# A change to a kernel

A Trainium2 kernel in Tile. Each change is traced through the code before it is run; then its result is given, and at the end why.

## The inputs

From the reference program:

~~~python
kernel_name = 'mk_adj_ffn_d2_adj_256_772a80'
~~~

The reference program's inputs, by name, type and shape:

~~~text
x: float32 [3327, 256]
adj: int32 [3327, 3327]
L0_gnn_W1: float32 [256, 256]
L0_gnn_b1: float32 [256]
L0_gnn_W2: float32 [256, 256]
L0_gnn_b2: float32 [256]
L0_gnn_W3: float32 [256, 256]
L0_gnn_b3: float32 [256]
L0_gnn_a: float32 [2, 256]
L0_ffn_gate_w: float32 [256, 16]
L0_ffn_gate_b: float32 [16]
L0_ffn_w1: float32 [16, 256, 512]
L0_ffn_w2: float32 [16, 256, 512]
L0_ffn_w3: float32 [16, 512, 256]
L1_gnn_W: float32 [256, 256]
L1_gnn_a: float32 [512, 1]
L1_ffn_ln_w: float32 [256]
L1_ffn_ln_b: float32 [256]
L1_ffn_W: float32 [256, 256]
L1_ffn_b: float32 [256]
~~~

## The kernel

This version passes the check below. Parts that the changes do not touch are left out, as marked.

~~~python
from collections import deque
from contextlib import ExitStack
from functools import partial
from itertools import cycle
import concourse.bass as bass
import concourse.tile as tile
from concourse import mybir
from concourse.masks import make_identity
from concourse._compat import with_exitstack
F32 = mybir.dt.float32
I32 = mybir.dt.int32
BF16 = mybir.dt.bfloat16
FP8 = mybir.dt.float8e4
AF = mybir.ActivationFunctionType
ALU = mybir.AluOpType
AX = mybir.AxisListType
PSUM = bass.MemoryType.PSUM
P = 128
ALPHA = 0.2
EPS = 1e-5
N_STEPS = 30
S = 100.0
G = 4
MOST = 6
@with_exitstack
def gat_moe_gat_recurrent_ffn(ctx: ExitStack, tc: tile.TileContext, a: dict, out: bass.AP):
    nc = tc.nc
    N, D = a["x"].shape
    KD = D // P
    NT = (N + P - 1) // P
    NP = NT * P
    PAIRS = NT // 2
    REST = N - 2 * P * (PAIRS - 1)
    assert NT % 2 == 0 and N == NP - 1
    E = a["gate_w"].shape[1]
    HID = a["w1"].shape[2]
    FH = HID // P
    assert D == 2 * P and KD == 2
    groups = [range(t, min(t + G, NT)) for t in range(0, NT, G)]
    groups0 = [range(0, 4), range(4, 10), range(10, 16), range(16, 22), range(22, 26)]
    groups1 = [range(max(t - 2, 0), t + 2) for t in range(0, NT, G)]
    groups2 = [range(t, min(t + 3, NT)) for t in range(0, NT, 3)]
    assert groups0[-1][-1] == NT - 1
    def rows(t):
        return P if t < NT - 2 else (REST + 1 - t % 2) // 2
    def spread(n):
        cut = n - n % 16
        return [r for r in ((0, cut), (cut, n)) if r[0] < r[1]]
    def every_partition(ap, n):
        return bass.AP(tensor=ap.tensor, offset=ap.offset, ap=[[0, P], [1, n]])
    const = ctx.enter_context(tc.tile_pool(name="const", bufs=1))
    small = ctx.enter_context(tc.tile_pool(name="small", bufs=4))
    state = ctx.enter_context(tc.tile_pool(name="state", bufs=1))
    x = state.tile([P, NT, D], F32, name="x")
    nc.vector.memset(x[:, NT - 1, :], 0.0)
    if REST < P:
        nc.vector.memset(x[:, NT - 2, :], 0.0)
    def move_pairs(dram, tile, c0, c1, into_dram):
        def move(dst, src):
            nc.sync.dma_start(*((dst, src) if into_dram else (src, dst)))
        full = min(c1, PAIRS - 1)
        if full > c0:
            move(
                dram[c0 * 2 * P : full * 2 * P, :].rearrange("(t p b) d -> p t (b d)", p=P, b=2),
                tile[:, : 2 * (full - c0), :].rearrange("p (t b) d -> p t (b d)", b=2),
            )
        if c1 == PAIRS:
            base, last = (PAIRS - 1) * 2 * P, 2 * (PAIRS - 1 - c0)
            for r0, r1 in spread(REST // 2):
                move(
                    dram[base + 2 * r0 : base + 2 * r1, :].rearrange("(p b) d -> p (b d)", b=2),
                    tile[r0:r1, last : last + 2, :].rearrange("p b d -> p (b d)"),
                )
            if REST % 2:
                move(dram[base + REST - 1 : base + REST, :], tile[REST // 2 : REST // 2 + 1, last, :])
    for ts in groups:
        move_pairs(a["x"], x[:, ts[0] : ts[-1] + 1, :], ts[0] // 2, (ts[-1] + 1) // 2, False)
    ident = const.tile([P, P], F32, name="ident")
    make_identity(nc, ident)
    neg_half = const.tile([P, MOST], F32, name="neg_half")
    nc.vector.memset(neg_half, -0.5)
    real = const.tile([P, 1], F32, name="real")
    nc.gpsimd.iota(
        real, pattern=[[0, 1]], base=rows(NT - 1), channel_multiplier=-1, allow_small_or_imprecise_dtypes=True
    )
    nc.vector.tensor_scalar(real, real, 0.0, None, op0=ALU.is_gt)
    def inverse(src, scale=1.0):
        n = len(src)
        mv = small.tile([P, MOST, 2], F32, name="mv")
        for j in range(n):
            st = small.tile([P, 6], F32, name="st")
            nc.vector.bn_stats(st, src[j])
            nc.vector.bn_aggr(mv[:, j, :], st)
        ve = small.tile([P, MOST], F32, name="ve")
        nc.vector.tensor_scalar(ve[:, :n], mv[:, :n, 1], EPS, 1.0 / scale**2, op0=ALU.add, op1=ALU.mult)
        r = small.tile([P, MOST], F32, name="rstd")
        power = nc.gpsimd.tensor_tensor(r[:, :n], ve[:, :n], neg_half[:, :n], ALU.pow)
        return r, mv, power.ins
    def normalized(src, dst, scale=1.0):
        r, mv, power = inverse(src, scale)
        for j in range(len(src)):
            nc.vector.tensor_scalar(
                dst[j], src[j], mv[:, j, 0:1], r[:, j : j + 1], op0=ALU.subtract, op1=ALU.mult
            )
        return power
    def without_mean(wv, n_out, ones, p):
        for k in range(KD):
            nc.tensor.matmul(p[:, :n_out], lhsT=ones, rhs=wv[:, k, :], start=(k == 0), stop=(k == KD - 1))
        for k in range(KD):
            nc.vector.scalar_tensor_tensor(
                wv[:, k, :], p[:, :n_out], -1.0 / D, wv[:, k, :], op0=ALU.mult, op1=ALU.add
            )
    def turned(two, work, ps):
        pt = ps.tile([P, 2, KD, P], F32, name="bank")
        hT = work.tile([P, 2, KD, P], F32, name="hT")
        for j in range(2):
            for k in range(KD):
                nc.tensor.transpose(pt[:, j, k, :], two[:, j, k * P : (k + 1) * P], ident)
        nc.scalar.copy(hT, pt)
        return hT
    def project(groups, wv, n_out, finish, work, ps, ps_p, aside, raw=True):
        pending = None
        def products(hT, t, r):
            for j in range(2):
                p = ps_p()
                for k in range(KD):
                    nc.tensor.matmul(
                        p[:, :n_out], lhsT=hT[:, j, k, :], rhs=wv[:, k, :], start=(k == 0), stop=(k == KD - 1)
                    )
                finish(t + j, p, *([r[:, j : j + 1]] if raw else []))
        for ts in groups:
            n = len(ts)
            tiles = [x[:, t, :] for t in ts]
            if raw:
                r, _, power = inverse(tiles)
            else:
                xn = work.tile([P, G, D], F32, name="xn")
                power = normalized(tiles, [xn[:, j, :] for j in range(n)])
            aside(ts, power)
            for j0 in range(0, n, 2):
                hT = turned(x[:, ts[j0] : ts[j0] + 2, :] if raw else xn[:, j0 : j0 + 2, :], work, ps)
                if pending:
                    products(*pending)
                pending = hT, ts[j0], r[:, j0 : j0 + 2] if raw else None
        products(*pending)
    class Scores:
        def __init__(self, pool, heads, s=None):
            self.s = pool.tile([P, NT, 2, heads], F32, name="s") if s is None else s
            self.row = pool.tile([P, NT, heads], F32, name="row")
            self.full = pool.tile([P, NT, heads], F32, name="full")
            self.part = pool.tile([P, NT, heads], F32, name="part")
            self.minus = pool.tile([P, NT, heads], F32, name="minus")
        def finish(self, t0, t1):
            nc.scalar.activation(self.full[:, t0:t1], self.s[:, t0:t1, 1], AF.Exp)
            nc.scalar.activation(self.part[:, t0:t1], self.s[:, t0:t1, 1], AF.Exp, scale=ALPHA)
            nc.scalar.activation(self.row[:, t0:t1], self.s[:, t0:t1, 0], AF.Exp, scale=1.0 - ALPHA)
            nc.vector.tensor_scalar(self.minus[:, t0:t1], self.part[:, t0:t1], -1.0, None, op0=ALU.mult)
    quick = []
    def attend(sc, wh, heads, row_groups, per_bank, finish, finished, pools, later, spread, leave=False):
        work, rows_p, ps_r, ps_o = pools
        W = wh.shape[3]
        most = max(len(ts) for ts in row_groups)
        parts = [(ts, h) for ts in row_groups for h in range(heads)]
        queue, by_dma, room = spread
        factors = dram.tile([NT * heads, P], F32, name=f"factors{heads}")
        def put_factors():
            p = ps_r.tile([P, 512], F32, name="bank")[: NT * heads, :P]
            nc.tensor.transpose(p, sc.row.rearrange("p t h -> p (t h)"), ident)
            lines = room()[: NT * heads, :P]
            nc.vector.tensor_copy(lines, p)
            queue.dma_start(factors, lines)
        def row_factors(ts, h):
            rb = rows_p.tile([P, most * P], F32, name="rb")
            if parts.index((ts, h)) >= by_dma:
                here = factors[ts[0] * heads + h : ts[0] * heads + h + 1, :]
                queue.dma_start(
                    rb[:, : len(ts) * P].rearrange("p (c q) -> p c q", q=P),
                    bass.AP(tensor=here.tensor, offset=here.offset, ap=[[0, P], [heads * P, len(ts)], [1, P]]),
                )
                return rb
            for c0 in range(0, len(ts), 4):
                some = ts[c0 : c0 + 4]
                p = ps_r.tile([P, 4, P], F32, name="bank")
                for c, t in enumerate(some):
                    nc.tensor.matmul(
                        p[:, c, :], lhsT=sc.row[:, t, h : h + 1].to_broadcast([P, P]), rhs=ident,
                        start=True, stop=True,
                    )
                nc.scalar.copy(
                    rb[:, c0 * P : (c0 + len(some)) * P], p[:, : len(some), :].rearrange("p c q -> p (c q)")
                )
            return rb
        def close(ts, h, po):
            for c, t in enumerate(ts):
                pr = rows(t)
                r = small.tile([P, 1], F32, name="r")
                nc.vector.reciprocal(r[:pr], po[c][:pr, W - 1 : W])
                finish(t, pr, h, po[c][:pr, : W - 1], r[:pr])
                yield
            if h == heads - 1:
                yield from finished(ts)
        closing = iter(())
        following = row_factors(*parts[0])
        for k, (ts, h) in enumerate(parts):
            n = len(ts)
            rb = following
            acc = [ps_o.tile([P, 512], F32, name=f"acc{q}") for q in range((n + per_bank - 1) // per_bank)]
            po = [acc[c // per_bank][:, (c % per_bank) * W : (c % per_bank + 1) * W] for c in range(n)]
            for j in range(NT):
                if j == 2 and k == 0:
                    put_factors()
                if j == (4 if k + 1 >= by_dma else NT // 2) and k + 1 < len(parts):
                    following = row_factors(*parts[k + 1])
                e = work.tile([P, most * P], F32, name="e")
                nc.scalar.activation(
# ... lines 216 to 218 left out
                pT = work.tile([P, most * P], F32, name="pT")
                masked = nc.vector.scalar_tensor_tensor(
                    pT[:, : n * P], e[:, : n * P], sc.part[:, j, h : h + 1],
                    adjT[:, j // 2, ts[0] * P : (ts[-1] + 1) * P, j % 2], op0=ALU.add, op1=ALU.mult,
                )
                for c in range(n):
                    nc.tensor.matmul(
                        po[c], lhsT=pT[:, c * P : (c + 1) * P], rhs=wh[:, j, h, :],
                        start=(j == 0 and c % per_bank == 0), stop=(j == NT - 1),
                        skip_group_check=True,
                    )
                if j >= 2 and (next(closing, later) is later and later and later[0] in quick or later and j % 2 == 0):
                    later.popleft()(masked.ins)
            for _ in closing:
                pass
            while later and later[0] in quick:
                later.popleft()(None)
            closing = close(ts, h, po)
        if leave:
            return closing
        for _ in closing:
            pass
        while later:
            later.popleft()(None)
    graph = ctx.enter_context(tc.tile_pool(name="graph", bufs=1))
    adj_pairs = graph.tile([P, PAIRS, NP], BF16, name="adjT")
    adjT = adj_pairs.bitcast(FP8).rearrange("p c (i b) -> p c i b", b=2)
    def take_graph(ts, behind):
        b = in_bytes
        first, n = ts[0] * P, len(ts) * P
        pieces = [(0, n, N + 1)]
        if first + n == NP:
            pieces = [(0, n - 2, N + 1), (n - 2, n - 1, N)]
            nc.sync.dma_start(b[n - 2 : n, :], no_row.bitcast(FP8))
        for r0, r1, w in pieces:
            with tc.issue_after(behind):
                behind = nc.gpsimd.dma_start(
                    b[r0:r1, :w],
                    bass.AP(
                        tensor=a["adj"].tensor, offset=a["adj"].offset + (first + r0) * N, ap=[[N, r1 - r0], [1, w]]
                    ),
                ).ins
        pairs = b.bitcast(BF16)[:n].rearrange("(c p i) n -> c i p n", p=P, i=2)
        for c in range(len(ts) // 2):
            for i in range(2):
                t = ts[0] + 2 * c + i
                nc.sync.dma_start(adj_pairs[:, :, t * P : (t + 1) * P], pairs[c, i], transpose=True)
        return behind
    CAP = NT * P
    SLOTS = (2 * N - E) // P + E
    ALWAYS = (2 * N + E * P // 2) // P + 2
    dram = ctx.enter_context(tc.tile_pool(name="dram", bufs=1, space=bass.MemoryType.DRAM))
    lists = dram.tile([E * CAP, 2], F32, name="lists")
    table_x = dram.tile([NP, D], F32, name="table_x")
    given = dram.tile([2 * NP + SLOTS * P, D], F32, name="given")
    in_bytes = dram.tile([MOST * P, NP], FP8, name="in_bytes")
    no_row = dram.tile([2, NP // 4], F32, name="no_row")
    rec = ctx.enter_context(tc.tile_pool(name="rec", bufs=1))
    lw = rec.tile([P, KD], F32, name="lw")
    lb = rec.tile([P, KD], F32, name="lb")
    fb = rec.tile([P, D], F32, name="fb")
    ones_r = rec.tile([P, P], F32, name="ones_r")
    def layer1_parameters():
        for dst, src in (
            (wv1[:, :, 2:], a["gW"].rearrange("(k p) c -> p k c", p=P)),
            (va.rearrange("p s d -> p (s d)"), every_partition(a["ga"], 2 * D)),
            (fW, a["fWT"].rearrange("(k p) d -> p k d", p=P)),
            (lw, a["ln_w"]),
            (lb, a["ln_b"]),
            (fb, every_partition(a["fb"], D)),
        ):
            tc.keep_in_program_order(nc.scalar.dma_start(dst, src))
        nc.vector.memset(ones_r, 1.0)
    def score_vectors():
        for k in range(KD):
            for s in range(2):
                tc.keep_in_program_order(
                    nc.vector.scalar_tensor_tensor(
                        prod, wv1[:, k, 2:], 1.0, va[:, s, :], op0=ALU.mult, op1=ALU.mult,
                        accum_out=wv1[:, k, s : s + 1],
                    )
                )
    with ExitStack() as moe:
        route_p = moe.enter_context(tc.tile_pool(name="route", bufs=1))
        ones = route_p.tile([P, P], F32, name="ones")
        nc.vector.memset(ones, 1.0)
        before = route_p.tile([P, P], F32, name="before")
        part = route_p.tile([P, 1], F32, name="part")
        rank = route_p.tile([P, 1, E], F32, name="rank")
        region = route_p.tile([P, 1, E], F32, name="region")
        pair = route_p.tile([P, NT, 2, 2], F32, name="pair")
        seen = route_p.tile([P, NT + 1, E], F32, name="seen")
        nc.vector.memset(seen[:, 0, :], 0.0)
        gw = route_p.tile([P, KD, E], F32, name="gate_w")
        gb = route_p.tile([P, 1, E], F32, name="gate_b")
        H = 2
        C = D // H
        keep = moe.enter_context(tc.tile_pool(name="keep0", bufs=1))
        wh = keep.tile([P, NT, H, C + 1], F32, name="wh")
        sc = Scores(keep, H)
        ps = moe.enter_context(tc.tile_pool(name="ps0", bufs=4, space=PSUM))
        ps_o = moe.enter_context(tc.tile_pool(name="ps0o", bufs=2, space=PSUM))
        nc.vector.memset(wh[:, :, :, C : C + 1], 1.0)
        def bank():
            return ps.tile([P, 512], F32, name="bank")
        with ExitStack() as pre:
            work = pre.enter_context(tc.tile_pool(name="work0", bufs=2))
            hold = pre.enter_context(tc.tile_pool(name="hold0", bufs=1))
            zero = hold.tile([P, E * CAP * 2 // P], F32, name="zero")
# ... lines 328 to 332 left out
            def once(name, shape, src):
                t = hold.tile(shape, F32, name=name)
                nc.gpsimd.dma_start(t, src)
                return t
            w1 = once("gw1", [P, H, D], a["W1"].rearrange("(h c) d -> c h d", c=P))
            w2 = once("gw2", [P, H, D], a["W2"].rearrange("(h c) d -> c h d", c=P))
# ... lines 339 to 342 left out
            wv = hold.tile([P, KD, D + 2 * H], F32, name="wv")
# ... lines 344 to 353 left out
            shift = hold.tile([P, 2, H], F32, name="shift")
# ... lines 355 to 363 left out
            def split0(t, p):
                nc.vector.tensor_tensor(
                    wh[:, t, :, :C], p[:, :D].rearrange("p (h c) -> p h c", h=H),
                    b3.rearrange("p (h c) -> p h c", h=H), ALU.add,
                )
                nc.vector.tensor_tensor(
                    sc.s[:, t], p[:, D : D + 2 * H].rearrange("p (s h) -> p s h", h=H), shift, ALU.add
                )
                if t % G == G - 1 or t == NT - 1:
                    sc.finish(t - t % G, t + 1)
            behind = None
            def first_rows(ts, power):
                nonlocal behind
                behind = power
                if ts is groups[3]:
                    take_graph(groups0[0], behind)
# ... lines 380 to 384 left out
            nc.gpsimd.dma_start(gb[:, 0, :], every_partition(a["gate_b"], E))
            def numbers(dst, pattern, base, step):
                nc.gpsimd.iota(
                    dst, pattern=pattern, base=base, channel_multiplier=step, allow_small_or_imprecise_dtypes=True
                )
# ... lines 390 to 396 left out
            )
        def add_scaled(t, pr, h, po, r):
            xs = x[:pr, t, h * C : (h + 1) * C]
            nc.vector.scalar_tensor_tensor(xs, po, r, xs, op0=ALU.mult, op1=ALU.add)
        run = moe.enter_context(tc.tile_pool(name="edge0", bufs=3))
        rows_p = moe.enter_context(tc.tile_pool(name="rows0", bufs=2))
        gate = moe.enter_context(tc.tile_pool(name="gate", bufs=1))
        turn = moe.enter_context(tc.tile_pool(name="turn", bufs=2))
        def route(ts):
# ... lines 406 to 422 left out
            def wide(col):
                return col[:, :n, None].to_broadcast(whole)
            def gtile(name):
                return gate.tile([P, MOST, E], F32, name=name)[:, :n, :]
            def gcol(name):
                return gate.tile([P, MOST], F32, name=name)
            logit, one, two, tmp = gtile("logit"), gtile("one"), gtile("two"), gtile("tmp")
            nc.vector.tensor_tensor(logit, pg, gb.to_broadcast(whole), ALU.add)
            def best(hot, m, r):
                nc.vector.tensor_reduce(m[:, :n], logit, AX.X, ALU.max)
                nc.vector.tensor_tensor(hot, logit, wide(m), ALU.is_equal)
                nc.vector.tensor_tensor(hot, hot, rank.to_broadcast(whole), ALU.mult)
                nc.vector.tensor_reduce(r[:, :n], hot, AX.X, ALU.max)
                nc.vector.tensor_tensor(hot, hot, wide(r), ALU.is_equal)
# ... lines 437 to 457 left out
            at = gate.tile([P, 2, MOST], F32, name="at")
            ati = gate.tile([P, 2, MOST], I32, name="ati")
# ... lines 460 to 473 left out
            def list_tokens(j, t, s, behind):
# ... lines 475 to 480 left out
                if behind:
                    tc.add_manual_dep(
# ... lines 483 to 496 left out
                def piece(behind):
                    if next(pieces, pieces) is not pieces:
                        later.appendleft(piece)
                quick.append(piece)
                later.append(piece)
        FIRST = 16
        EARLY = groups0[2][-1] + 1
        assert EARLY < NT - 1 and (2 * P * EARLY - E * (P - 1)) / P >= FIRST
        SETS = 3
        BLOCKS = 4
        BLOCK = E * NT // BLOCKS
        assert BLOCK * BLOCKS == E * NT and BLOCK <= P
        hold = moe.enter_context(tc.tile_pool(name="hold1", bufs=1))
        table = hold.tile([1, 2, SLOTS], I32, name="table")
        used = hold.tile([1, 1], I32, name="used")
        which = hold.tile([P, SLOTS], I32, name="which")
        to = hold.tile([P, SLOTS], I32, name="to")
        weight = hold.tile([P, SLOTS], F32, name="weight")
        taken = hold.tile([E, 1], F32, name="taken")
        first_set = hold.tile([P, 3 * KD * HID], F32, name="first_set")
        row = gate.tile([P, MOST, D], F32, name="row")
        listed = row.rearrange("p j d -> p (j d)")[:BLOCK, : BLOCKS * P * 2]
        listed = listed.rearrange("c (b p k) -> c b p k", b=BLOCKS, k=2)
        begin = hold.tile([P, BLOCKS], F32, name="begin")
        numbers(begin, [[BLOCK * P, BLOCKS]], 0, P)
        two = rec.tile([P, 2, SLOTS], F32, name="prod")
        numbers(two[:, 0, :], [[1, SLOTS]], 0, 0)
        numbers(two[:, 1, :], [[P, SLOTS]], 2 * NP, 1)
        cnt = hold.tile([E, 6], F32, name="cnt")
        cnti = hold.tile([E, 1], I32, name="cnti")
        vec = hold.tile([E, 3], F32, name="vec")
        nc.vector.tensor_copy(vec[:, 0:1], part[:E])
        room_m = rec.tile([P, 2, SLOTS], F32, name="bb")
        room_r = rec.tile([P, 3, SLOTS], F32, name="fW")
        room_p = rec.tile([P, BLOCKS, SLOTS], F32, name="va")
        room_t = rec.tile([P, 2, SLOTS], F32, name="wc")
        def find_tiles(end, s0, n):
            here = slice(s0, s0 + n)
            nc.sync.dma_start(
                listed.rearrange("c b p k -> c b (p k)"), lists.rearrange("(b c p) k -> c b (p k)", c=BLOCK, p=P)
            )
            pc = bank()
            nc.tensor.matmul(pc[:E, 0:1], lhsT=seen[:, end, :], rhs=ones[:, 0:1], start=True, stop=True)
            nc.vector.tensor_copy(cnt[:, 0:1], pc[:E, 0:1])
            nc.vector.tensor_scalar(cnt[:, 1:2], pc[:E, 0:1], float(P - 1 if s0 else 0), None, op0=ALU.add)
            nc.vector.tensor_copy(cnti, cnt[:, 1:2])
            nc.vector.tensor_scalar(cnti, cnti, 7, None, op0=ALU.arith_shift_right)
# ... lines 544 to 546 left out
            yield
            nc.tensor.matmul(pc[:E, 1:2], lhsT=before[:E, :E], rhs=cnt[:, 2:3], start=True, stop=True)
            if s0:
                nc.tensor.matmul(pc[0:1, 2:3], lhsT=cnt[:, 2:3], rhs=ones[:E, 0:1], start=True, stop=True)
                nc.vector.tensor_copy(used, pc[0:1, 2:3])
            nc.vector.tensor_copy(cnt[:, 3:4], pc[:E, 1:2])
# ... lines 553 to 558 left out
            yield
            tile_no = two[:, 0, :n]
            mine = room_m[:E, :, :n]
            nc.vector.tensor_scalar(mine[:, 0, :], tile_no[:E], cnt[:, 4:5], None, op0=ALU.is_ge)
# ... lines 563 to 565 left out
            if s0:
                nc.vector.tensor_tensor(cnt[:, 3:4], cnt[:, 3:4], taken, ALU.subtract)
            nc.vector.tensor_scalar(vec[:, 1:2], part[:E], float(CAP), None, op0=ALU.mult)
            nc.vector.scalar_tensor_tensor(
                vec[:, 1:2], cnt[:, 3:4], -float(P), vec[:, 1:2], op0=ALU.mult, op1=ALU.add
# ... lines 571 to 574 left out
            yield
            pq = bank()[:, : 3 * n].rearrange("p (q s) -> p q s", q=3)
            for q in range(3):
                nc.tensor.matmul(
                    pq[:, q, :], lhsT=vec[:, q : q + 1].to_broadcast([E, P]), rhs=mine[:, 1, :], start=True, stop=True
                )
            nc.vector.tensor_copy(table[:, 0, here], pq[0:1, 0, :])
# ... lines 582 to 594 left out
            valid = rowf[:, 2, :]
            nc.vector.tensor_scalar(valid, rowf[:, 1, :], part[:, 0:1], None, op0=ALU.is_gt)
            yield
            pick = room_p[:BLOCK, :, :n]
            for b in range(BLOCKS):
                nc.vector.tensor_scalar(
                    pick[:, b, :], rowf[:BLOCK, 0, :], begin[:BLOCK, b : b + 1], None, op0=ALU.is_equal
                )
            yield
            pw = bank()[:, : 2 * n].rearrange("p (k s) -> p k s", k=2)
            for k in range(2):
                for b in range(BLOCKS):
                    nc.tensor.matmul(
                        pw[:, k, :], lhsT=listed[:, b, :, k], rhs=pick[:, b, :], start=(b == 0), stop=(b == BLOCKS - 1)
                    )
            second, tof, spare = room_t[:, 0, :n], room_t[:, 1, :n], two[:, 1, here]
            nc.vector.tensor_scalar(second, pw[:, 0, :], float(NP), -float(NP), op0=ALU.is_ge, op1=ALU.mult)
            nc.vector.tensor_tensor(which[:, here], second, pw[:, 0, :], ALU.add)
            nc.vector.tensor_copy(weight[:, here], pw[:, 1, :])
            nc.vector.tensor_tensor(tof, pw[:, 0, :], spare, ALU.subtract)
            nc.vector.tensor_tensor(tof, tof, valid, ALU.mult)
            nc.vector.tensor_tensor(to[:, here], tof, spare, ALU.add)
        places = []
        def gathered(s):
            if s % 3 == 0 or s == ALWAYS:
                places.append(rows_p.tile([P, MOST * P], F32, name="rb"))
            row = places[-1][:, (s % 3) * D : (s % 3 + 1) * D]
            nc.gpsimd.indirect_dma_start(
                out=row, out_offset=None, in_=table_x[: EARLY * P, :] if s < FIRST else table_x,
                in_offset=bass.IndirectOffsetOnAxis(ap=which[:, s : s + 1], axis=0),
            )
            return row
        behind = None
        sets = [first_set]
        def matrices(s):
            if s == 1:
                sets.append(keep.tile([P, NT * H * (C + 1)], F32, name="wh"))
            size = 3 * KD * HID
            if s % SETS == 0:
                m = first_set
            else:
                m = sets[1][:, (s % SETS - 1) * size : (s % SETS) * size]
            third = size // 3
            return (
                m[:, :third].rearrange("p (k h) -> p k h", k=KD),
                m[:, third : 2 * third].rearrange("p (k h) -> p k h", k=KD),
# ... lines 641 to 643 left out
        def weights(s):
            nonlocal behind
            with tc.issue_after(behind) if behind else ExitStack():
                e, new = nc.values_load_multi_w_load_instructions(
                    table[0:1, 0:2, s], engines=[mybir.EngineType.SP], min_val=0, max_val=E - 1,
                    skip_runtime_bounds_check_because="numbers of experts, and 0 or 1",
                )[1]
            kw = {} if s < SETS or s in fresh else {"cond": new}
            if s < SETS:
                ew[s] = matrices(s)
            w1, w2, w3 = ew[s % SETS]
            nc.sync.dma_start(w1, a["w1"][bass.ds(e, 1)].rearrange("e (k p) h -> p (e k) h", p=P), **kw)
            nc.sync.dma_start(w2, a["w2"][bass.ds(e, 1)].rearrange("e (k p) h -> p (e k) h", p=P), **kw)
            behind = nc.sync.dma_start(w3, a["w3"][bass.ds(e, 1)].rearrange("e (f p) o -> p (e f) o", p=P), **kw).ins
        def recurrence_parameters(bank):
            pb = bank()[:, :D]
            for k in range(KD):
                nc.tensor.matmul(
                    pb, lhsT=lb[:, k : k + 1].to_broadcast([P, P]), rhs=fW[:, k, :], start=(k == 0), stop=(k == KD - 1)
                )
            nc.vector.tensor_tensor(bb, pb, fb, ALU.add)
            nc.vector.tensor_scalar(bb, bb, S, None, op0=ALU.mult)
            pc = bank()[:, :D]
            for k in range(KD):
                nc.vector.tensor_scalar(wc[:, k, :], fW[:, k, :], lw[:, k : k + 1], None, op0=ALU.mult)
                nc.tensor.matmul(pc, lhsT=ones_r, rhs=wc[:, k, :], start=(k == 0), stop=(k == KD - 1))
            for k in range(KD):
                nc.vector.scalar_tensor_tensor(wc[:, k, :], pc, -1.0 / D, wc[:, k, :], op0=ALU.mult, op1=ALU.add)
                nc.vector.tensor_scalar(wc[:, k, :], wc[:, k, :], S, None, op0=ALU.mult)
        def features_first(row):
            pt = ps_o.tile([P, 512], F32, name="acc0")[:, :D].rearrange("p (k q) -> p k q", k=KD)
            hT = turn.tile([P, 2, KD, P], F32, name="hT")[:, 0]
            for k in range(KD):
                nc.tensor.transpose(pt[:, k, :], row[:, k * P : (k + 1) * P], ident)
            nc.scalar.copy(hT, pt)
            return hT
        def product(hT, w):
            p = bank().rearrange("p (f q) -> p f q", f=FH)
            for f in range(FH):
                for k in range(KD):
                    nc.tensor.matmul(
                        p[:, f, :], lhsT=w[:, k, f * P : (f + 1) * P], rhs=hT[:, k, :],
                        start=(k == 0), stop=(k == KD - 1),
                    )
            return p
        def edge(name):
            return run.tile([P, MOST * P], F32, name=name)[:, :HID].rearrange("p (f q) -> p f q", f=FH)
        ahead = deque()
        def results(s, hidT):
            w3 = ew[s % SETS][2]
            po = ps_o.tile([P, 512], F32, name="acc1")[:, :D]
            for f in range(FH):
                nc.tensor.matmul(po, lhsT=hidT[:, f, :], rhs=w3[:, f, :], start=(f == 0), stop=(f == FH - 1))
            y0 = 6 * KD * HID + s % 2 * D
            y = sets[1][:, y0 : y0 + D]
            nc.vector.tensor_scalar(y, po, weight[:, s : s + 1], None, op0=ALU.mult)
            put = nc.gpsimd.indirect_dma_start(
                out=given, out_offset=bass.IndirectOffsetOnAxis(ap=to[:, s : s + 1], axis=0), in_=y, in_offset=None
            )
            tc.declare_no_dep(put.ins, group="given", reason="no two results have the same row")
            tc.add_to_no_dep_group("given", put.ins)
        def work_off(s0, s1, aside):
            hT = features_first(ahead.popleft())
            made = None
            for s in range(s0, s1 + 1):
# ... lines 709 to 717 left out
                if s < s1:
# ... lines 719 to 722 left out
                    nc.scalar.activation(act, pa, AF.Silu)
                    next(aside, None)
                    pb = product(hT, ew[s % SETS][1])
                    made = edge("pT")
# ... lines 727 to 731 left out
                if s + SETS - 1 < s1:
                    weights(s + SETS - 1)
                next(aside, None)
        def begin_tiles():
            yield from find_tiles(EARLY, 0, FIRST)
            yield
            weights(0)
        later = deque()
        closing = attend(
            sc, wh, H, groups0, 3, add_scaled, route, (run, rows_p, ps, ps_o), later,
            (nc.sync, 4, lambda: first_set), True,
        )
        ahead.append(gathered(3))
        weights(1)
        def aside():
            for _ in closing:
                if later:
                    later.popleft()(None)
                yield
            while later:
                for _ in range(min(2, len(later))):
                    later.popleft()(None)
                yield
            yield from find_tiles(NT, FIRST, SLOTS - FIRST)
        prod = rec.tile([P, D], F32, name="prod")
        fW = rec.tile([P, KD, D], F32, name="fW")
        wc = rec.tile([P, KD, D], F32, name="wc")
        bb = rec.tile([P, D], F32, name="bb")
        wv1 = rec.tile([P, KD, D + 2], F32, name="wv1")
        va = rec.tile([P, 2, D], F32, name="va")
# ... lines 762 to 772 left out
    kept = dram.tile([NP, D], F32, name="kept")
    steps = ctx.enter_context(tc.tile_pool(name="steps", bufs=2))
    ps = ctx.enter_context(tc.tile_pool(name="ps2", bufs=2, space=PSUM))
    with ExitStack() as st:
        keep = st.enter_context(tc.tile_pool(name="keep2", bufs=1))
        s_wh = keep.tile([P, NT, 1, D + 3], F32, name="s_wh")
        wh = s_wh[:, :, :, 2:]
        sc = Scores(keep, 1, s_wh[:, :, 0, 0:2].rearrange("p t (s h) -> p t s h", h=1))
        work = st.enter_context(tc.tile_pool(name="work2", bufs=2))
        ps_o = st.enter_context(tc.tile_pool(name="ps2o", bufs=2, space=PSUM))
        names = cycle(("th", "z", "zT"))
        def add_results(some):
            for ts in some:
                n, two = len(ts), []
                for k in range(2):
                    here = slice(k * NP + ts[0] * P, k * NP + (ts[-1] + 1) * P)
                    two.append(steps.tile([P, G, D], F32, name=next(names))[:, :n, :])
                    nc.sync.dma_start(two[k], given[here, :].rearrange("(t p) d -> p t d", p=P))
                here = x[:, ts[0] : ts[-1] + 1, :]
                for k in range(2):
                    nc.vector.tensor_tensor(here, here, two[k], ALU.add)
        without_mean(wv1, D + 2, ones_r, ps.tile([P, 512], F32, name="bank"))
        recurrence_parameters(lambda: ps.tile([P, 512], F32, name="bank"))
        add_results(groups1[:3])
        tc.keep_in_program_order(nc.vector.memset(wh[:, :, :, D : D + 1], 1.0))
        count = 1
        def spot():
            nonlocal count
            count += 1
            return ps_o.tile([P, 512], F32, name=f"acc{count % 3}")
        def split1(t, p, r):
            nc.scalar.activation(s_wh[:, t, 0, : D + 2], p[:, : D + 2], AF.Copy, scale=r)
            for ts in groups1:
                if t == ts[-1]:
                    sc.finish(ts[0], t + 1)
        project(
            groups1, wv1, D + 2, split1, work, ps, spot,
            lambda ts, power: add_results(groups1[groups1.index(ts) + 3 :][:1]),
        )
        nc.vector.tensor_scalar(wh[:, NT - 1], wh[:, NT - 1], real[:, 0:1], None, op0=ALU.mult)
        run = st.enter_context(tc.tile_pool(name="edge2", bufs=3))
        rows_p = st.enter_context(tc.tile_pool(name="rows2", bufs=2))
        fin = st.enter_context(tc.tile_pool(name="fin2", bufs=2))
        def add_elu(t, pr, h, po, r):
            low = fin.tile([P, D], F32, name="low")
            high = fin.tile([P, D], F32, name="high")
            nc.vector.tensor_scalar(low[:pr], po, r, 0.0, op0=ALU.mult, op1=ALU.min)
            nc.vector.tensor_scalar(high[:pr], po, r, 0.0, op0=ALU.mult, op1=ALU.max)
            nc.scalar.activation(low[:pr], low[:pr], AF.Exp)
            nc.vector.scalar_tensor_tensor(high[:pr], low[:pr], -1.0, high[:pr], op0=ALU.add, op1=ALU.add)
            nc.vector.tensor_tensor(x[:pr, t, :], x[:pr, t, :], high[:pr], ALU.add)
        def begin_state(ts):
            here = slice(ts[0] * P, (ts[-1] + 1) * P)
            nc.sync.dma_start(kept[here, :].rearrange("(t p) d -> p t d", p=P), x[:, ts[0] : ts[-1] + 1, :])
            yield
            tiles = [x[:, t, :] for t in ts]
            normalized(tiles, tiles, S)
        attend(
            sc, wh, 1, groups2, 1, add_elu, begin_state, (run, rows_p, ps, ps_o), deque(),
            (nc.sync, 1, lambda: fin.tile([P, D], F32, name="low")),
        )
    with ExitStack() as st:
        ps_t = st.enter_context(tc.tile_pool(name="ps3t", bufs=2, space=PSUM))
        turns = cycle((ps, ps_t))
        ps_o = st.enter_context(tc.tile_pool(name="ps3o", bufs=2, space=PSUM))
        last_p = st.enter_context(tc.tile_pool(name="last", bufs=2))
        def inv_norm(stats, n):
            v = small.tile([P, G, 2], F32, name="v")
            for j in range(n):
                nc.vector.bn_aggr(v[:, j, :], stats[:, j, :])
            r = small.tile([P, G], F32, name="rr")
            nc.gpsimd.tensor_scalar(r[:, :n], v[:, :n, 1], EPS, None, op0=ALU.add)
            nc.gpsimd.tensor_tensor(r[:, :n], r[:, :n], neg_half[:, :n], ALU.pow)
            return r
        def turn_group(ts):
            n = len(ts)
            hs = x[:, ts[0] : ts[0] + n, :]
            th = steps.tile([P, G, D], F32, name="th")
            z = steps.tile([P, G, D], F32, name="z")
            nc.scalar.activation(th[:, :n, :], hs, AF.Tanh, scale=1.0 / S)
            nc.gpsimd.tensor_tensor(th[:, :n, :], th[:, :n, :], hs, ALU.add)
            nc.scalar.activation(z[:, :n, :], th[:, :n, :], AF.Silu, scale=1.0 / S)
            stats = small.tile([P, G, 6], F32, name="stats")
            pool = next(turns)
            pt = [pool.tile([P, 2, KD, P], F32, name="bank") for _ in range(0, n, 2)]
            for j in range(n):
                nc.vector.bn_stats(stats[:, j, :], z[:, j, :])
                for k in range(KD):
                    tc.keep_in_program_order(
                        nc.tensor.transpose(pt[j // 2][:, j % 2, k, :], z[:, j, k * P : (k + 1) * P], ident)
                    )
            return pt, stats
        def next_state(step, ts, pt, stats):
            n = len(ts)
            hs = x[:, ts[0] : ts[0] + n, :]
            rr = inv_norm(stats, n)
            zT = steps.tile([P, G, KD, P], F32, name="zT")
            for c in range(n // 2):
                nc.scalar.copy(zT[:, 2 * c : 2 * c + 2, :, :], pt[c])
            po = ps_o.tile([P, G, D], F32, name="po")
            for j in range(n):
                for k in range(KD):
                    tc.keep_in_program_order(
                        nc.tensor.matmul(
                            po[:, j, :], lhsT=zT[:, j, k, :], rhs=wc[:, k, :],
                            start=(k == 0), stop=(k == KD - 1),
                        )
                    )
            for j in range(n):
                nc.vector.scalar_tensor_tensor(
                    x[:, ts[0] + j, :], po[:, j, :], rr[:, j : j + 1], bb, op0=ALU.mult, op1=ALU.add
                )
            if step == N_STEPS - 1:
                here = slice(ts[0] * P, (ts[-1] + 1) * P)
                old = last_p.tile([P, G, D], F32, name="old")
                nc.sync.dma_start(old[:, :n, :], kept[here, :].rearrange("(t p) d -> p t d", p=P))
                nc.vector.scalar_tensor_tensor(hs, hs, 1.0 / S, old[:, :n, :], op0=ALU.mult, op1=ALU.add)
                move_pairs(out, hs, ts[0] // 2, (ts[-1] + 1) // 2, True)
        parts = [(step, ts) for step in range(N_STEPS) for ts in groups]
        for i in range(0, len(parts), 2):
            two = [part + turn_group(part[1]) for part in parts[i : i + 2]]
            for part in two:
                next_state(*part)
_OUT = ((3327, 256), "float32")
def kernel(**inputs):
    import numpy as _np
    import concourse.bacc as _bacc
    import concourse.tile as _tile
    from concourse import mybir as _mybir
    from concourse.bass_utils import run_bass_kernel_spmd as _run
    def halves(v):
        return v.reshape(2, 128).T
    laid_out = {
        "x": inputs["x"],
        "adj": inputs["adj"],
        "W1": inputs["L0_gnn_W1"],
        "b1": halves(inputs["L0_gnn_b1"]),
        "W2": inputs["L0_gnn_W2"],
        "b2": halves(inputs["L0_gnn_b2"]),
        "W3T": inputs["L0_gnn_W3"].T,
        "b3": inputs["L0_gnn_b3"],
        "aT": inputs["L0_gnn_a"].T,
        "gate_w": inputs["L0_ffn_gate_w"],
        "gate_b": inputs["L0_ffn_gate_b"],
        "w1": inputs["L0_ffn_w1"],
        "w2": inputs["L0_ffn_w2"],
        "w3": inputs["L0_ffn_w3"],
        "gW": inputs["L1_gnn_W"],
        "ga": inputs["L1_gnn_a"].reshape(-1),
        "ln_w": halves(inputs["L1_ffn_ln_w"]),
        "ln_b": halves(inputs["L1_ffn_ln_b"]),
        "fWT": inputs["L1_ffn_W"].T,
        "fb": inputs["L1_ffn_b"],
    }
    nc = _bacc.Bacc("TRN2", target_bir_lowering=False, num_devices=1)
    arrays, args = {}, {}
    for name, v in laid_out.items():
        v = _np.ascontiguousarray(v)
        arrays[f"in_{name}_dram"] = v
        args[name] = nc.dram_tensor(f"in_{name}_dram", v.shape, _mybir.dt.from_np(v.dtype), kind="ExternalInput").ap()
    out = nc.dram_tensor("out_0_dram", _OUT[0], _mybir.dt.from_np(_np.dtype(_OUT[1])), kind="ExternalOutput").ap()
    with _tile.TileContext(nc) as tc:
        gat_moe_gat_recurrent_ffn(tc, args, out)
    r = _run(nc, [arrays], core_ids=[0])
    return r.results[0]["out_0_dram"]
~~~

## The check

Each version is built for the chip and then run in the instruction-level simulator with its race detector on. The run must end, and the outputs must be finite and agree with the reference within bounds. A version can fail by a data race, a semaphore race, a deadlock, NaN or inf, wrong values, a read of memory that it has not written, or a refusal by the build. The simulator fills memory that was never written with NaN and refuses most reads of bytes that still belong to an earlier tile. Tile gives a tile its slot at its first write; tiles of one tag take their slots in the order in which the code first writes them, while other ready work may be reordered; a deadlock over slots is found when the kernel is built. The race detector takes semaphore waits and drains, with what follows from them, as order. Queue order serves between TensorE's matmuls and transposes, except in the row-tile case below; on another engine it does not order a compute instruction's write after an earlier compute instruction's read, whatever the distance. It also counts as data races, when nothing orders them, two engines on one PSUM bank and 32-partition quadrant, reads included; two matmuls from different row tiles of one tiling mode into one bank and quadrant; and two Pool instructions in which different Q7 cores both read or both write the same 16 partitions, the cores being counted from each operand's start partition. A wait on an engine's compute instruction covers its earlier compute instructions. Most reads of SBUF or PSUM bytes last written under another tensor's name are refused, padding included.

## Change 1, to the kernel above

~~~diff
--- before.py
+++ after.py
@@ -9,6 +9,7 @@
 from concourse._compat import with_exitstack
 F32 = mybir.dt.float32
 I32 = mybir.dt.int32
+I16 = mybir.dt.int16
 BF16 = mybir.dt.bfloat16
 FP8 = mybir.dt.float8e4
 AF = mybir.ActivationFunctionType
@@ -844,7 +845,9 @@
             nc.gpsimd.tensor_scalar(r[:, :n], v[:, :n, 1], EPS, None, op0=ALU.add)
             nc.gpsimd.tensor_tensor(r[:, :n], r[:, :n], neg_half[:, :n], ALU.pow)
             return r
-        def turn_group(ts):
+        apart = [dram.tile([G * P, 2, D], I16, name=f"apart{q}") for q in range(2)]
+        spare_p = st.enter_context(tc.tile_pool(name="spare", bufs=2))
+        def activated(ts):
             n = len(ts)
             hs = x[:, ts[0] : ts[0] + n, :]
             th = steps.tile([P, G, D], F32, name="th")
@@ -853,28 +856,48 @@
             nc.gpsimd.tensor_tensor(th[:, :n, :], th[:, :n, :], hs, ALU.add)
             nc.scalar.activation(z[:, :n, :], th[:, :n, :], AF.Silu, scale=1.0 / S)
             stats = small.tile([P, G, 6], F32, name="stats")
-            pool = next(turns)
-            pt = [pool.tile([P, 2, KD, P], F32, name="bank") for _ in range(0, n, 2)]
             for j in range(n):
                 nc.vector.bn_stats(stats[:, j, :], z[:, j, :])
-                for k in range(KD):
-                    tc.keep_in_program_order(
-                        nc.tensor.transpose(pt[j // 2][:, j % 2, k, :], z[:, j, k * P : (k + 1) * P], ident)
-                    )
-            return pt, stats
-        def next_state(step, ts, pt, stats):
+            return z, stats
+        def turn_here(ts):
+            n = len(ts)
+            z, stats = activated(ts)
+            pool = next(turns)
+            zT = steps.tile([P, G, KD, P], F32, name="zT")
+            for c in range(n // 2):
+                pt = pool.tile([P, 2, KD, P], F32, name="bank")
+                for j in range(2):
+                    for k in range(KD):
+                        tc.keep_in_program_order(
+                            nc.tensor.transpose(pt[:, j, k, :], z[:, 2 * c + j, k * P : (k + 1) * P], ident)
+                        )
+                nc.scalar.copy(zT[:, 2 * c : 2 * c + 2, :, :], pt)
+            return lambda j, k: zT[:, j, k, :], stats
+        def turn_away(ts, q):
+            n = len(ts)
+            z, stats = activated(ts)
+            parts = spare_p.tile([P, G, 2, D], I16, name="parts")
+            nc.scalar.copy(parts[:, :n], z[:, :n].bitcast(I16).rearrange("p j (d b) -> p j b d", b=2))
+            nc.sync.dma_start(
+                apart[q][: n * P].rearrange("(j p) b d -> p j (b d)", p=P),
+                parts[:, :n].rearrange("p j b d -> p j (b d)"),
+            )
+            zT = spare_p.tile([P, KD, G * P], F32, name="zTa")
+            nc.sync.dma_start(
+                zT.bitcast(I16)[:, :, : n * 2 * P],
+                apart[q][: n * P].rearrange("t b d -> (t b) d"), transpose=True,
+            )
+            return lambda j, k: zT[:, k, j * P : (j + 1) * P], stats
+        def next_state(step, ts, zT, stats):
             n = len(ts)
             hs = x[:, ts[0] : ts[0] + n, :]
             rr = inv_norm(stats, n)
-            zT = steps.tile([P, G, KD, P], F32, name="zT")
-            for c in range(n // 2):
-                nc.scalar.copy(zT[:, 2 * c : 2 * c + 2, :, :], pt[c])
             po = ps_o.tile([P, G, D], F32, name="po")
             for j in range(n):
                 for k in range(KD):
                     tc.keep_in_program_order(
                         nc.tensor.matmul(
-                            po[:, j, :], lhsT=zT[:, j, k, :], rhs=wc[:, k, :],
+                            po[:, j, :], lhsT=zT(j, k), rhs=wc[:, k, :],
                             start=(k == 0), stop=(k == KD - 1),
                         )
                     )
@@ -888,11 +911,20 @@
                 nc.sync.dma_start(old[:, :n, :], kept[here, :].rearrange("(t p) d -> p t d", p=P))
                 nc.vector.scalar_tensor_tensor(hs, hs, 1.0 / S, old[:, :n, :], op0=ALU.mult, op1=ALU.add)
                 move_pairs(out, hs, ts[0] // 2, (ts[-1] + 1) // 2, True)
-        parts = [(step, ts) for step in range(N_STEPS) for ts in groups]
-        for i in range(0, len(parts), 2):
-            two = [part + turn_group(part[1]) for part in parts[i : i + 2]]
-            for part in two:
-                next_state(*part)
+        AWAY = (1, 3, 5)
+        parts = [(step, i) for step in range(N_STEPS) for i in range(len(groups))]
+        ready = {}
+        begun = cycle((0, 1))
+        def begin(at, away):
+            if at < len(parts) and (parts[at][1] in AWAY) == away:
+                ts = groups[parts[at][1]]
+                ready[at] = turn_away(ts, next(begun)) if away else turn_here(ts)
+        for at in range(-4, len(parts)):
+            begin(at + 4, True)
+            if at >= -1:
+                begin(at + 1, False)
+            if at >= 0:
+                next_state(parts[at][0], groups[parts[at][1]], *ready.pop(at))
 _OUT = ((3327, 256), "float32")
 def kernel(**inputs):
     import numpy as _np
~~~

### Trace

1. Hunks in order.
 - `I16` is added.
 - `apart` makes two DRAM tiles [512, 2, 256] I16. `spare_p` is an SBUF pool with 2 bufs.
 - `turn_group` is split. `activated` holds tags th, z, stats. `turn_here` holds PSUM tag bank and SBUF tag zT. `turn_away` holds tags parts and zTa plus `apart[q]`, with two SP DMAs.
 - `next_state` takes a callable `zT(j, k)` and no longer copies from PSUM.
 - The pairwise loop becomes a skewed loop with `AWAY = (1, 3, 5)`, `ready` and `begun`.

2. Geometry. N = 3327, so NT = 26 and NP = 3328. `groups` has 7 entries: six with n = 4 and index 6 with n = 2. AWAY holds only n = 4 groups, so `n * 2 * P` = 1024 and every slice in `turn_away` is a full tile. `parts` has 30*7 = 210 entries.

3. Is the split into halves exact? The source is `z[:, :n].bitcast(I16)`, [128, 4, 512], viewed as `p j b d` with stride 2 on d. It has three free dims, matching `parts[:, :n]`, and both are in SBUF. ScalarE computes in fp32. Any 16-bit integer is below 2^24 in magnitude, so int16 to fp32 to int16 returns the same value. NaN-like patterns cannot arise, since the halves are read as integers. Copy needs no bias or scale. The bits survive.

4. Where does each half land? The store puts parts[p, j, b, d] at apart row j*128+p, half b, column d. The transpose reads `(t b) d`, [1024, 256]; strides 512 and 256 merge into one row step. The destination is [128, 2, 1024] I16. The graph code uses the same form: source [128, 1664], destination [128, 13, 128], with column block c going to the middle dim. Here dest[p, k, 2t+b] = source[2t+b, k*128+p]. As fp32, word t of block k holds the low half first and the high half second, so it is z of token t, feature k*128+p. `zT[:, k, j * P : (j + 1) * P]` is therefore features by tokens, the stationary operand that `wc[:, k, :]` needs. Values match the PE route.

5. Is the transpose legal? It is issued from SP, writes SBUF, and its elements have 2 bytes. The 1024 rows are a multiple of 16, and 256 columns are two blocks of 128. The Trainium skill lists "2-byte (bf16, fp16)" and does not name int16; no arithmetic touches the data, so the size is what should count. Alignment: SBUF tiles are padded to multiples of 32 bytes, and block k starts 2048 bytes on. The row count, 1024 against the passing 128, is new. The skill gives no upper limit for it. This stays a small residual risk.

6. Two transposing streams in flight corrupt each other, the Trainium skill's DMA page warns. All transposes here are on `nc.sync`, one stream, and no gather with transpose is printed. Closed.

7. DRAM ordering. A store to `apart[q]`, then a transpose that reads it: the same SP queue orders nothing about landing, so a completion wait is needed. `apart` is a pool tile, so accesses are tracked and Tile emits that semaphore wait. Reuse: `begun` gives q = 0 to part 1, 1 to part 3, 0 to part 5. Part 5's store is a write after part 1's transpose read, also tracked. No open race.

8. Loop by hand.
 - at=-3: away 1. at=-1: away 3, here 0.
 - at=0: state 0. at=1: away 5, here 2, state 1.
 - at=2: state 2. at=3: here 4, state 3.
 - at=4: away 8, state 4. at=5: here 6, state 5.
 - at=6: away 10, here 7, state 6. at=8: away 12, here 9, state 8.

 Part p needs state p-7. Away p is begun in iteration p-4 and here p in iteration p-1, both later than iteration p-7. Part 8 at at=4 reads x of group 1 after state 1. At the end, at=209 asks for 213 and 210, both refused by `at < len(parts)`. Part 209 (index 6) was begun at at=208. Every `ready.pop(at)` finds its entry.

9. Deadlock over zTa? At at=1 the third zTa (part 5) meets two slots, held by parts 1 and 3, and slot 1 is released only by matmuls of state 1, written later. What do those matmuls need? zTa of part 1, already filled; a `po` slot, freed by state 0; and earlier PE work kept in program order, the transposes of part 2. Those need z(2).
 - z slots: z(5) is freed by its `bn_stats` and the copy into parts(5); parts(5) needs parts(1), freed by its store; z(0) is freed by its transposes.
 - Nothing in that chain reads zTa of part 5.
 
 The blocked transpose waits while the other work is ready. Even with SP held in code order, state 1 needs only earlier SP DMAs. The same holds for part 12 behind 8 and 10. No cycle.

10. The stats tag has 4 bufs. Live sets: {1,3,5,2} at at=1, {8,6,10,7} at at=6, {8,10,12,9} at at=8. Four at most. The steps tag zT: 6 and 7 are live at at=6, two of two. th drains within `activated`.

11. PSUM. ps 2 banks, ps_t 2, po 2 slots of 4096 B = 4 banks, total 8 as before. The bank tag: each `turn_here` takes at most 2 from one pool, each freed by its copy. PE and ScalarE touch one bank only in write-then-copy order, which is tracked. In `po`, j=1's `start` clears bits after j=0's two matmuls have finished.

12. SBUF growth is 2*(4096+4096) = 16384 B. Roughly: x 26.6 KB, graph 86.5 KB, rec about 12 KB, steps 24.6 KB, last 8.2 KB, small a few KB; about 180 KB in all, well below 208 KiB. `keep2` and its companions are already closed.

13. Names. The local `parts` in `turn_away` does not touch the outer list. `def begin` rebinds the name that `find_tiles` closes over (`begin[:BLOCK, ...]`), yet that generator belongs to the moe block and is consumed there; the driver of `work_off` is left out in part, but its results feed `given`, traced before. Each lambda closes over its own call's zT. Bytes: zTa is written whole before its reads, through a bitcast of the same tile; parts is whole too.

14. Weighing. No fault follows from the printed lines. The riskiest access is the int16 DMA transpose of 1024 rows into the bitcast zTa. The mapping of step 4 and the graph transpose's identical form close it, leaving a build refusal over dtype or shape as the main doubt, then the slot wait of step 9. The forecast is a pass.

Verdict before the run: it passes the check (chance of passing: 77 in 100).

### Result

The version passed the check. It also gave the right result on a Trainium2 chip.

## Why change 1 passed

A near version produced NaN or inf:

~~~text
NonfiniteError: parts_10297 has 497 nan elements, 0.1895904541015625%
~~~

From that version to this one:

~~~diff
--- before.py
+++ after.py
@@ -846,5 +846,5 @@
             nc.gpsimd.tensor_tensor(r[:, :n], r[:, :n], neg_half[:, :n], ALU.pow)
             return r
-        apart = [dram.tile([G * P, 2, D], BF16, name=f"apart{q}") for q in range(2)]
+        apart = [dram.tile([G * P, 2, D], I16, name=f"apart{q}") for q in range(2)]
         spare_p = st.enter_context(tc.tile_pool(name="spare", bufs=2))
         def activated(ts):
@@ -881,9 +881,9 @@
             nc.sync.dma_start(
                 apart[q][: n * P].rearrange("(j p) b d -> p j (b d)", p=P),
-                parts[:, :n].bitcast(BF16).rearrange("p j b d -> p j (b d)"),
+                parts[:, :n].rearrange("p j b d -> p j (b d)"),
             )
             zT = spare_p.tile([P, KD, G * P], F32, name="zTa")
             nc.sync.dma_start(
-                zT.bitcast(BF16)[:, :, : n * 2 * P],
+                zT.bitcast(I16)[:, :, : n * 2 * P],
                 apart[q][: n * P].rearrange("t b d -> (t b) d"), transpose=True,
             )
~~~

The risk is carrying fp32 bits as 16-bit halves. The low half of an fp32 number is arbitrary: read as bf16, an all-ones exponent field with a nonzero mantissa is NaN.

`parts` was int16 in both versions, but the near one stored it through `parts[:, :n].bitcast(BF16)` into a BF16 `apart`. Its message counts 497 NaN in `parts_10297`. 497 / 0.001895904541015625 is 262144 = 128*4*2*256, the whole tile. Random low halves give about 131072 * 127/32768 = 508, so the count fits harmless low halves. The first flagged access is likely that store, since the message names the tile, not the instruction.

The passing version types `apart`, the store and `zT.bitcast(I16)` as int16, where no pattern is NaN. `nc.scalar.copy` between int16 views is exact: the Trainium skill gives ScalarE fp32 arithmetic, and 16-bit integers fit. The DMAs only move bytes. The destination's column order restores low half, then high half, so `zT[:, k, j * P : (j + 1) * P]` is fp32 z again.

The deciding rule, that the check rejects NaN seen through a float view, comes from the message. The near version on a chip: not run; nothing computes on those bf16 views. The int16 version gave the right result there.

The trace in hindsight. The forecast was right. Step 3 decided it, with "NaN-like patterns cannot arise, since the halves are read as integers", and step 4 gave the layout.

Step 9 has one false phrase: state 1 needs "a `po` slot, freed by state 0". `ps3o` has `bufs=2`, so state 1 takes the second, unused slot; the finding of no cycle stands.

The live sets, the 16384 bytes of growth, the 8 banks and parts 209 and 213 recount correctly. The result settles step 5's doubts about int16 and 1024 rows, for build and chip, and step 9's about slots. Step 13 rested partly on the left-out driver of `work_off`, and step 12 on rough sums.

To carry over. When a change moves fp32 data as 16-bit halves, check the dtype of every view on the way: tile, DRAM buffer, both DMA operands. A bf16 view of low halves shows NaN to the check, and an int16 view cannot.
